# A change to a kernel

A Trainium2 kernel in raw Bass. Each change is traced through the code before it is run; then its result is given, and at the end why.

## The inputs

From the reference program:

~~~python
kernel_name = 'mk_metaformer_d4_conv_nhwc768_r4_90e6b5'
~~~

The reference program's inputs, by name, type and shape:

~~~text
x: float32 [1, 16, 16, 192]
L0_conv_wq: float32 [12, 16, 192]
L0_conv_bq: float32 [12, 16]
L0_conv_wk: float32 [12, 16, 192]
L0_conv_bk: float32 [12, 16]
L0_conv_wv: float32 [12, 16, 192]
L0_conv_bv: float32 [12, 16]
L0_conv_rel_pos_h: float32 [31, 16]
L0_conv_rel_pos_w: float32 [31, 16]
L0_conv_proj_w: float32 [192, 192]
L0_conv_proj_b: float32 [192]
L0_ffn_Wg: float32 [192, 8]
L0_ffn_W1: float32 [8, 192, 768]
L0_ffn_b1: float32 [8, 768]
L0_ffn_W2: float32 [8, 768, 192]
L0_ffn_b2: float32 [8, 192]
L1_conv_qkv_w: float32 [192, 576]
L1_conv_qkv_b: float32 [576]
L1_conv_proj_w: float32 [192, 192]
L1_conv_proj_b: float32 [192]
L1_conv_rel_pos_h: float32 [63, 16]
L1_conv_rel_pos_w: float32 [63, 16]
L1_ffn_Wr: float32 [192, 8]
L1_ffn_br: float32 [8]
L1_ffn_Wfc: float32 [8, 192, 768]
L1_ffn_bfc: float32 [8, 768]
L1_ffn_Wproj: float32 [8, 768, 192]
L1_ffn_bproj: float32 [8, 192]
L2_conv_qkv_w: float32 [192, 576]
L2_conv_qkv_b: float32 [576]
L2_conv_proj_w: float32 [192, 192]
L2_conv_proj_b: float32 [192]
L2_conv_rel_pos_h: float32 [63, 16]
L2_conv_rel_pos_w: float32 [63, 16]
L2_ffn_ln1_w: float32 [192]
L2_ffn_ln2_w: float32 [192]
L2_ffn_c_attn_w: float32 [576, 192]
L2_ffn_c_proj_w: float32 [192, 192]
L2_ffn_w_g: float32 [8, 192]
L2_ffn_c_fc: float32 [8, 192, 768]
L2_ffn_c_proj_e: float32 [8, 768, 192]
L3_conv_gate_w: float32 [8, 192]
L3_conv_w1: float32 [8, 768, 192]
L3_conv_b1: float32 [8, 768]
L3_conv_w2: float32 [8, 192, 768]
L3_conv_b2: float32 [8, 192]
L3_conv_ws1: float32 [768, 192]
L3_conv_bs1: float32 [768]
L3_conv_ws2: float32 [192, 768]
L3_conv_bs2: float32 [192]
L3_ffn_Wg_s: float32 [1, 192, 384]
L3_ffn_Wu_s: float32 [1, 192, 384]
L3_ffn_Wd_s: float32 [1, 384, 192]
L3_ffn_Wg_r: float32 [8, 192, 384]
L3_ffn_Wu_r: float32 [8, 192, 384]
L3_ffn_Wd_r: float32 [8, 384, 192]
L3_ffn_W_router: float32 [192, 8]
L3_ffn_expert_bias: float32 [8]
~~~

## The kernel

This version passes the check below. Parts that the changes do not touch are left out, as marked.

~~~python
from contextlib import ExitStack
import concourse.bass as bass
from concourse import mybir
F32 = mybir.dt.float32
F32R = mybir.dt.float32r
BF16 = mybir.dt.bfloat16
U32 = mybir.dt.uint32
ALU = mybir.AluOpType
ACT = mybir.ActivationFunctionType
AX = mybir.AxisListType
P = 128
SIDE = 16
T = SIDE * SIDE
TT = T // P
C = 192
KC = 2
CH = C // KC
CR = C - P
NH = 12
HD = C // NH
SLOT = 64
PAIRS = NH // 2
GROUPS = NH // 4
# ... lines 24 to 27 left out
E = 8
HB = 3
# ... lines 30 to 33 left out
CONST = {}
# ... lines 35 to 40 left out
ATTN = (dict(rel=True, eps=1e-6), dict(rel=True, eps=1e-6), dict(rel=True, eps=1e-6), dict(rel=False, eps=1e-5))
MOE = (
# ... lines 43 to 45 left out
    dict(n=9, act="gelu", b=True, rbias=False, over_all=False, cap=False, eps=1e-6),
# ... lines 47 to 53 stand in the diff
GROUP_KINDS = (("static",) * 2 + ("dynamic",) * 4, ("static",) * 2 + ("dynamic",) * 4, ("static",) * 4,
               ("shared",) * 2 + ("static",) * 2 + ("dynamic",) * 4, ("shared",) * 2 + ("static",) * 2 + ("dynamic",) * 4)
GROUP0 = [sum(len(kinds) for kinds in GROUP_KINDS[:m]) for m in range(6)]
SHARED = [kinds.count("shared") for kinds in GROUP_KINDS]
ROUTED = [len(kinds) - SHARED[m] for m, kinds in enumerate(GROUP_KINDS)]
ROUTED0 = [sum(ROUTED[:m]) for m in range(6)]
# ... lines 60 to 66 stand in the diff
CENTRED = (True, True, True, False, False)
FUNC = {"relu": ACT.Relu, "gelu_tanh": ACT.Gelu_apprx_tanh, "gelu": ACT.Gelu, "glu": ACT.Silu}
BLOCKS = (("attn", 0), ("moe", 0), ("attn", 1), ("moe", 1), ("attn", 2), ("attn", 3), ("moe", 2), ("moe", 3), ("moe", 4))
LN_WEIGHT = {("attn", 3): 0, ("moe", 2): 1}
LN_OF = {(kind, n): TT * (k + (2 if k >= BLOCKS.index(("attn", 3)) else 1)) for k, (kind, n) in enumerate(BLOCKS)}
def metaformer_kernel(nc, a, out):
    ctx = ExitStack()
    with ctx:
        def sb(name, shape, dt=F32):
            return ctx.enter_context(nc.sbuf_tensor(name, shape, dt))
        def sem(name):
            return ctx.enter_context(nc.semaphore(name))
        x = sb("x", [P, TT, C])
        tln = sb("tln", [P, TT, C])
        stats = {eps: sb(f"stats_{name}", [P, TT, 9]) for name, eps in (("a", 1e-6), ("b", 1e-5))}
# ... lines 82 to 95 stand in the diff
        qTs = stage1[0:CH, 0:512].rearrange("p (c t) -> p c t", c=KC)
        relall = stage1[:, 512:2000].rearrange("p (t r n) -> p t r n", t=TT, r=RELS)
# ... lines 98 to 116 stand in the diff
        v_st = sb("v_st", [P, TT, NH, 32])
# ... lines 118 to 122 left out
        xdT = qT[:, :, :].rearrange("p a t -> p (a t)").rearrange("p (c s) -> p c s", c=KC)
        comb = kT[:, :, :].rearrange("p a t -> p (a t)").rearrange("p (t s) -> p t s", t=TT)
        silu_g = q_st[:, 0].rearrange("p n s -> p (n s)")[:, 0:HB * P]
        disp = sb("disp", [P, TT, USED], F32R)
        xn_hi, xn_lo = sb("xn_hi", [P, TT, 2 * P], F32R), sb("xn_lo", [P, TT, 2 * P], F32R)
# ... lines 128 to 130 left out
        ylast = sb("ylast", [P, C])
# ... lines 132 to 138 stand in the diff
        many = sb("many", [E, E])
# ... lines 140 to 144 left out
        expl = sb("expl", [P, TT, E])
# ... lines 146 to 152 stand in the diff
        rden = sb("rden", [P, TT])
# ... lines 154 to 162 left out
        begun = sb("begun", [1, 16, E])
# ... lines 164 to 170 stand in the diff
        B_S, B_PT, B_O, B_PROJ = ((6, 7), (0, 1)), (2, 3), (4, 5, 4), (6, 7)
        B_LN, B_WARM, B_B1T = (7, 6), 0, 5
        B_HP, B_HT, B_TAIL, B_SUM = ((0, 1), (2, 3)), (5, 6), 7, 4
        B_XD, B_LAST, B_COUNT = (0, 1), (2, 3), 5
# ... lines 175 to 178 left out
        w1_in = [sem(f"expert_pair_w1_in{p}") for p in range(4)]
        w2_in = [sem(f"expert_pair_w2_in{p}") for p in range(4)]
        b1_in, b1_out, b1_row_in, lnm_in = sem("b1_in"), sem("b1_rows_out"), sem("b1_rows_in"), sem("lnm_in")
        sh_w1_in, sh_w2_in = sem("shared_w1_in"), sem("shared_w2_in")
# ... lines 183 to 188 left out
        var_ready, rstd_ready, xn_ready = sem("var_ready"), sem("rstd_ready"), sem("xn_ready")
# ... lines 190 to 196 left out
        v_psum, v_ready = sem("v_psum"), sem("v_ready")
# ... lines 198 to 203 left out
        o_psum, o_ready = sem("o_psum"), sem("o_ready")
# ... lines 205 to 210 stand in the diff
        blocks_ready, begun_psum, owner_ready = sem("overflow_blocks_ready"), sem("first_blocks_psum"), sem("block_owners_ready")
        ylast_clear, b2_in, tail_ready = sem("last_rows_cleared"), sem("b2_in"), sem("gate_columns_ready")
        xn_hi_ready, xn_lo_ready = sem("xn_high_ready"), sem("xn_low_ready")
# ... lines 214 to 216 left out
        xd_psum, xd_act, xd_dve = sem("static_tokens_psum"), sem("static_tokens_act"), sem("static_tokens_dve")
        xd2_psum, xd2_act, xd2_dve = sem("dynamic_tokens_psum"), sem("dynamic_tokens_act"), sem("dynamic_tokens_dve")
        w1c_act, w1c_pool, w1c_dve = sem("block_w1_copied_act"), sem("block_w1_copied_pool"), sem("block_w1_copied_dve")
        w2c_act, w2c_pool, w2c_dve = sem("block_w2_copied_act"), sem("block_w2_copied_pool"), sem("block_w2_copied_dve")
        hp_psum, hp_ready = sem("hidden_psum"), sem("hidden_ready")
# ... lines 222 to 226 left out
        def ln_bank(t, rows):
# ... lines 228 to 235 stand in the diff
# ... lines 236 to 238 left out
        def kT_copies(n, by_act):
# ... lines 240 to 251 stand in the diff
# ... lines 252 to 274 left out
        def _(sp):
            def load_w1(m, p):
# ... lines 277 to 284 left out
                else:
                    sp.dma_start(rw1[:, pair, 0:768], w[pair, :, 0:768].rearrange("e p n -> p e n")).then_inc(w1_in[p], 16)
                    if m == 4:
# ... lines 288 to 312 stand in the diff
                if i:
                    sp.dma_start(wqkv[0:CH, i % 2], a[f"A{i}_wqkv"]).then_inc(aw_in[i], 16)
# ... lines 315 to 342 left out
            for kind, n in BLOCKS:
                if kind == "attn":
# ... lines 345 to 362 left out
                    if n < 3:
                        for p in range(2 if n else 0, 4):
                            load_w1(n, p)
                        for p in range(4):
                            load_w2(n, p)
                    if n == 2:
                        for m in (3, 4):
                            load_small(m)
# ... lines 371 to 373 left out
                elif n < 2:
# ... lines 375 to 377 left out
                    if n == 0:
# ... lines 379 to 382 left out
                        sp.dma_start(lnm[0:CR, 1:2], a["lnw"][P - CH:CH, 1, 1:2], allow_slow_non_contiguous=True).then_inc(lnm_in, 16)
                        sp.dma_start(lnm[CR:P, 1:2], a["lnw"][P - CH:CH, 1, 1:2], allow_slow_non_contiguous=True).then_inc(lnm_in, 16)
                    done = DYN0[n + 1]
                    sp.wait_ge(w1c_act, done)
# ... lines 387 to 393 stand in the diff
                    sp.wait_ge(w2c_act, done)
# ... lines 395 to 422 left out
        def _(pool):
            def ln(n):
                pool.wait_ge(var_ready, TT * (n + 1))
                pool.tensor_tensor(rstd[:, :], moments[:, :, 1], minus_half[:, :], ALU.pow).then_inc(rstd_ready, 1)
# ... lines 427 to 446 left out
            def attn(n):
                for t in range(TT if n == 0 else 0):
                    pool.wait_ge(rel_in[t], 16)
# ... lines 450 to 458 stand in the diff
# ... lines 459 to 466 left out
            def slot_tables():
# ... lines 468 to 472 left out
                pool.tensor_scalar(many[:, :], consts[0:E, CONST["iota"]], 32.0, None, ALU.mult).then_inc(tables_ready, 1)
                for k in range(4):
                    pool.wait_ge(tables_ready, tables + 1 + k)
# ... lines 476 to 492 stand in the diff
# ... lines 493 to 507 left out
                def w1_copy(d):
                    if d:
                        pool.wait_ge(hp_psum, 2 * (GROUP0[m] + SHARED[m] + STATIC_GROUPS + d))
# ... lines 511 to 517 stand in the diff
# ... lines 518 to 533 left out
# ... lines 534 to 539 stand in the diff
            for kind, n in BLOCKS:
# ... lines 541 to 553 left out
        def _(act):
            def x_transposed(k, weight):
                kind, n = BLOCKS[k]
                act.wait_ge(xT_psum, TT * k + 1)
# ... lines 558 to 565 stand in the diff
                    ins = act.activation(xT[0:rows, :, 0:P], ln_bank(0, rows), ACT.Copy)
                ins.then_inc(xT_act, 1)
            def attn(n):
# ... lines 569 to 612 left out
                def turned(p):
                    act.wait_ge(pT_psum, n * PAIRS + p + 1)
                    act.activation(pT[:, p % 3, 0].rearrange("p h t -> p (h t)"), bank[B_PT[0]][:, :], ACT.Copy).then_inc(pT_act, 1)
                exps(0)
                exps(1)
# ... lines 618 to 639 stand in the diff
                n1, n2 = w1_width(m), a[f"M{m}_w2"].shape[2]
# ... lines 641 to 662 stand in the diff
                                   scale=rstd[:, t:t + 1] if CENTRED[m] and not cfg["rbias"] else 1.0).then_inc(expl_ready, 1)
# ... lines 664 to 682 left out
                def w1_copy(d):
                    if d:
                        act.wait_ge(hp_psum, 2 * (GROUP0[m] + sh + STATIC_GROUPS + d))
# ... lines 686 to 692 stand in the diff
# ... lines 693 to 733 left out
            for k, (kind, n) in enumerate(BLOCKS):
# ... lines 735 to 737 left out
                else:
# ... lines 739 to 746 stand in the diff
                if k == 0:
                    pe.wait_ge(ident_in, 16)
# ... lines 749 to 758 stand in the diff
# ... lines 759 to 762 left out
            def attn(n, k):
# ... lines 764 to 912 left out
                def scales(g):
                    if g == 0:
                        pe.wait_ge(v_ready, n + 1)
                    pe.wait_ge(rwide_ready, 4 * (GROUPS * n + g + 1))
                    if n == 0 and g == 0:
                        pe.wait_ge(b1T_ready, 2)
                    if g:
                        pe.wait_ge(o_ready, GROUPS * n + g)
                    for t in range(TT):
                        ins = pe.matmul(scales_bank(g)[:, t * P:(t + 1) * P], rwide[:, (GROUPS * n + g) % 2, t, :], ident, start=True, stop=True)
# ... lines 923 to 933 stand in the diff
# ... lines 934 to 951 left out
            def moe(m, k):
# ... lines 953 to 962 left out
                def router():
                    pe.wait_ge(mw_in[m], {0: 16, 1: 48, 2: 48, 3: 16, 4: 48}[m])
                    for t in range(TT):
# ... lines 966 to 969 left out
                        for c in range(KC):
                            rows = (P, CR)[c]
                            ins = pe.matmul(tail[:, RT + t * E:RT + (t + 1) * E], xT[0:rows, c, t * P:(t + 1) * P],
# ... lines 973 to 980 stand in the diff
# ... lines 981 to 990 left out
                def static_tokens():
# ... lines 992 to 994 left out
                    for t in range(TT):
                        pe.wait_ge(disp_ready, TT * m + t + 1)
                        for c in range(KC):
# ... lines 998 to 1004 stand in the diff
                def dynamic_tokens():
                    pe.wait_ge(glu_ready if glu else hp_ready, sh + 1 if glu else 2 * (GROUP0[m] + sh) + 2)
                    for t in range(TT):
# ... lines 1008 to 1014 stand in the diff
                def used(r, n):
                    return n - 1 if r == ROUTED[m] - 1 and not cfg["cap"] else n
                def up(g):
                    at = GROUP0[m] + g
                    kind, n = GROUP_KINDS[m][g], tiles(m, g)
# ... lines 1020 to 1031 stand in the diff
                        d = DYN0[m] + r - STATIC_GROUPS
                        if r == STATIC_GROUPS:
                            pe.wait_ge(xd2_act, OPEN[m] + 1)
                            pe.wait_ge(xd2_dve, OPEN[m] + 1)
# ... lines 1036 to 1070 stand in the diff
                    at = GROUP0[m] + g
# ... lines 1072 to 1159 left out
                for r in range(ROUTED[m]):
# ... lines 1161 to 1164 left out
                        add(r - 1)
# ... lines 1166 to 1171 stand in the diff
                    nln += 1
# ... lines 1173 to 1176 left out
        def _(dve):
            own = [0]
            def then(ins):
                own[0] += 1
# ... lines 1181 to 1187 stand in the diff
                    then(dve.bn_stats(stats[eps][:, t, 0:6], src[:, t, :]))
# ... lines 1189 to 1197 stand in the diff
                        dve.tensor_scalar(dst[:, t, 0:C], src[:, t, :], moments[:, t, 0:1], None, ALU.subtract).then_inc(xn_ready, 1)
                    return
                dve.wait_ge(rstd_ready, n + 1)
                for t in range(TT):
                    dve.tensor_scalar(dst[:, t, 0:C], src[:, t, :], moments[:, t, 0:1], rstd[:, t:t + 1], ALU.subtract, ALU.mult)\
                        .then_inc(xn_ready, 1)
            def x_transposed(k, weight):
                kind, n = BLOCKS[k]
                dve.wait_ge(xT_psum, TT * (k + 1))
# ... lines 1207 to 1214 stand in the diff
                    ins = dve.tensor_copy(xT[0:rows, :, P:T], ln_bank(1, rows))
                ins.then_inc(xT_dve, 1)
            def attn(n):
# ... lines 1218 to 1326 left out
                def scaled(g):
                    dve.wait_ge(scale_ready, GROUPS * n + g + 1)
                    dve.wait_ge(o_psum, GROUPS * n + g + 1)
# ... lines 1330 to 1339 stand in the diff
# ... lines 1340 to 1362 left out
            def moe(m):
                cfg = MOE[m]
                glu, sh, w, cap = cfg["act"] == "glu", SHARED[m], width(m), cfg["cap"]
# ... lines 1366 to 1386 stand in the diff
                if cfg["rbias"]:
# ... lines 1388 to 1427 left out
                def gate():
# ... lines 1429 to 1442 left out
                    if not cap:
                        then(dve.scalar_tensor_tensor(g2[:, :], csum[:, :], 1.0, rden[:, :], ALU.subtract, ALU.mult))
                        then(dve.scalar_tensor_tensor(g21[:, :], csum[:, :], 2.0, rden[:, :], ALU.subtract, ALU.mult))
# ... lines 1446 to 1454 stand in the diff
                    dve.wait_ge(begun_psum, OPEN[m] + 1)
# ... lines 1456 to 1484 left out
                def w1_copy(d, i):
                    if d:
                        dve.wait_ge(hp_psum, 2 * (GROUP0[m] + sh + STATIC_GROUPS + d))
# ... lines 1488 to 1494 stand in the diff
# ... lines 1495 to 1503 left out
                def combine_turned(r):
                    for t in range(TT):
                        dve.wait_ge(combT_psum, TT * (ROUTED0[m] + r) + t + 1)
                        dve.tensor_copy(combT[:, r % 2, t * P:(t + 1) * P], bank[B_HT[t]][:, CT]).then_inc(combT_ready, 1)
# ... lines 1508 to 1529 left out
                else:
# ... lines 1531 to 1541 left out
# ... lines 1542 to 1552 stand in the diff
# ... lines 1553 to 1580 left out
                for t in range(TT):
# ... lines 1582 to 1585 left out
                    else:
                        then(ins)
# ... lines 1588 to 1594 stand in the diff
            dve.wait_ge(x_in, 16)
            nln, at = 0, None
            for k, (kind, n) in enumerate(BLOCKS):
                if (kind, n) == ("attn", 3):
                    ln(nln, x, 1e-5, tln, src_at=at)
                    nln += 1
                    dve.wait_ge(xn_ready, 2 * nln)
                    ln(nln, tln, 1e-5)
# ... lines 1603 to 1609 stand in the diff
                at = (attn if kind == "attn" else moe)(n)
# ... lines 1611 to 1697 left out
~~~

## The check

Each version is built for the chip and then run in the instruction-level simulator with its race detector on. The run must end, and the outputs must be finite and agree with the reference within bounds. A version can fail by a data race, a semaphore race, a deadlock, NaN or inf, wrong values, a read of memory that it has not written, or a refusal by the build. The simulator fills memory that was never written with NaN and refuses most reads of bytes that still belong to an earlier tile.

## Change 1, to the kernel above

~~~diff
--- before.py
+++ after.py
@@ -47,7 +47,6 @@
     dict(n=9, act="glu", b=False, rbias=True, over_all=False, cap=False, eps=1e-5),
 )
 CHUNKS = 2 * HB
-ROWS = (P, CR + 1)
 SLOTS = 3 * T
 EARLY = SLOTS - 2 * T
 USED = SLOTS - 32
@@ -60,7 +59,11 @@
 DYN0 = [sum(kinds.count("dynamic") for kinds in GROUP_KINDS[:m]) for m in range(6)]
 OPEN = (0, 1, None, 2, 3)
 BIAS = (0, 1, None, 2, None)
-W1_LOADS = (2, 4, 8, 10, 15)
+BIASED = (0, 1, 3)
+W1_LOADS = (3, 6, 10, 13, 18)
+BIAS_PARTS = 3
+W1_WIDTH = 768 + 384
+BIAS_AT = slice(W1_WIDTH, W1_WIDTH + 384 // 2)
 STATIC_GROUPS = 2
 SUMS_OF = 1 + TT
 WARM_LN, WARM_ROUTER = 3, 4
@@ -82,14 +85,15 @@
         moments = sb("moments", [P, TT, 2])
         minus_half = sb("minus_half", [P, TT])
         rstd = sb("rstd", [P, TT])
-        xn = sb("xn", [P, TT, C + 1])
+        xn = sb("xn", [P, TT, C])
+        scaled_xn = sb("scaled_xn", [P, TT, C])
         xT = sb("xT", [P, KC, T])
         consts = sb("consts", [P, CONST_W])
         ident = consts[:, CONST["ident"]]
         warm = sb("warm", [P, T])
-        rw1 = sb("rw1", [P, E, KC * 768])
+        rw1 = sb("rw1", [P, E, BIAS_AT.stop])
         rw2 = sb("rw2", [P, E, CHUNKS * C])
-        sw1 = sb("sw1", [P, 4, KC * 768])
+        sw1 = sb("sw1", [P, 4, BIAS_AT.stop])
         sw2 = sb("sw2", [P, 4, CHUNKS * C])
         stage1 = sw1[:, :, :].rearrange("p k n -> p (k n)")
         stage2 = sw2[:, :, :].rearrange("p k n -> p (k n)")
@@ -98,19 +102,21 @@
         rel = stage1[:, 2000:2768].rearrange("p (t a r n) -> p t a r n", t=TT, a=2, r=SIDE)
         rwide = stage1[:, 2768:3280].rearrange("p (g t r) -> p g t r", g=2, t=TT)
         probs = stage1[:, 3280:5328].rearrange("p (q h t k) -> p q h t k", q=2, h=2, t=TT)
-        oT = stage1[:, 5328:6096].rearrange("p (g t) -> p g t", g=GROUPS)
+        oT = stage1[:, 512:1280].rearrange("p (g t) -> p g t", g=GROUPS)
         pT = stage2[:, 0:3072].rearrange("p (q t h k) -> p q t h k", q=3, t=TT, h=2)
         rscale = stage2[:, 3072:3584].rearrange("p (g t) -> p g t", g=2)
         xb = stage2[:, 3584:3968].rearrange("p (t c) -> p t c", t=TT)
         bq4 = stage2[:, 3968:4160]
-        b1 = stage2[:, 4416:4416 + 3 * 9 * CHUNKS].rearrange("p (i n) -> p i n", i=3)
+        b1 = sb("b1", [P, 3, 9 * CHUNKS])
+        b1_rest = sb("b1_rest", [P, 3, 9 * CHUNKS])
+        b1_parts = sb("b1_parts", [P, BIAS_PARTS, 3, 9 * CHUNKS], BF16)
         wqkv = sb("wqkv", [P, 2, KC, 3 * C])
         wproj = sb("wproj", [P, 2, GROUPS, C])
         bqkv = sb("bqkv", [P, 3 * C])
         bproj = sb("bproj", [P, C])
         bq_col = sb("bq_col", [CH, 3, KC])
         reltab = sb("reltab", [CH, RELH])
-        shw1 = wqkv[:, :, :, :].rearrange("p i c n -> p (i c n)")[:, 0:KC * 768]
+        shw1 = wqkv[:, :, :, :].rearrange("p i c n -> p (i c n)")[:, 0:BIAS_AT.stop]
         shw2 = wproj[:, :, :, :].rearrange("p i g n -> p (i g n)")
         q_st = sb("q_st", [P, TT, NH, SLOT])
         k_st = sb("k_st", [P, TT, NH, SLOT])
@@ -132,7 +138,8 @@
         combT = sb("combT", [P, 2, T])
         wr = sb("wr", [P, 5, KC, E])
         rbias = sb("rbias", [P, 2, TT, E])
-        b1T = sb("b1T", [9 * CHUNKS, 3, P])
+        b1T = sb("b1T", [9 * CHUNKS, BIAS_PARTS, P], BF16)
+        one_rows = sb("one_rows", [P, P], BF16)
         lnw = sb("lnw", [CH, 2, KC])
         lnm = sb("lnm", [P, KC])
         later = sb("later", [P, SLOTS - EARLY])
@@ -146,7 +153,7 @@
         hits = sb("hits", [P, TT, 2, E])
         first = hits[:, :, 0]
         sel = sb("sel", [P, TT, E], BF16)
-        counting = sb("counting", [P, 2, P], BF16)
+        counting = sb("counting", [P, 3, P], BF16)
         chosen = sb("chosen", [P, TT, E])
         den = sb("den", [P, TT])
         csum = sb("csum", [P, TT])
@@ -164,7 +171,7 @@
         owner = sb("owner", [1, 16], U32)
         gates = sb("gates", [P, TT, E + 1])
         scratch = nc.dram_tensor("rel_scratch", [3, T, RELW], F32, kind="Internal").ap()
-        b1_rows = nc.dram_tensor("b1_rows", [3, 9 * CHUNKS, P], F32, kind="Internal").ap()
+        b1_rows = nc.dram_tensor("b1_rows", [3, BIAS_PARTS, 9 * CHUNKS, P], BF16, kind="Internal").ap()
         bank = [ctx.enter_context(nc.psum_tensor(f"bank{i}", [P, 512], F32)) for i in range(8)]
         B_QT0, B_QK, B_REL, B_V = (0, 2), (1, 2), (3, 4, 5, 6), (7, 5, 5, 5)
         B_KT, B_QT_FIRST, B_QT_SECOND, B_QT_REST = (0, 1, 2), 3, (0, 1), 4
@@ -205,6 +212,8 @@
         proj_psum = sem("proj_psum")
         tables_ready, pad_ready, thirds_ready = sem("slot_tables_ready"), sem("weight_rows_cleared"), sem("lnm_cleared")
         b1T_psum, b1T_ready = sem("b1T_psum"), sem("b1T_ready")
+        b1_clear = sem("b1_unused_columns_cleared")
+        b1_split, one_rows_ready, scaled_ready = sem("b1_parts_ready"), sem("one_rows_ready"), sem("scaled_tokens_ready")
         r_psum, negm_ready, expl_ready = sem("router_psum"), sem("neg_logit_max_ready"), sem("exp_logits_ready")
         sel_ready, pos_psum, gates_ready = sem("selection_ready"), sem("positions_psum"), sem("gates_ready")
         counting_ready, count_psum = sem("counting_tables_ready"), sem("counts_psum")
@@ -228,8 +237,9 @@
             return bank[B_LN[t]][0:rows, 0:KC * P].rearrange("p (k n) -> p k n", k=KC)
         def keys_of(n, t):
             return (t + 1) * P if n == 3 else T
-        def b1_row(m, e, e_end):
-            return b1_rows[BIAS[m]:BIAS[m] + 1, e * CHUNKS:e_end * CHUNKS, :].rearrange("a (e c) n -> a e (c n)", c=CHUNKS)
+        def b1_row(m, b, e, e_end):
+            rows = b1_rows[BIAS[m], :, e * CHUNKS:e_end * CHUNKS, :]
+            return rows.rearrange("p (e b c) n -> p b e (c n)", b=2, c=HB)[:, b]
         def scores_bank(p, h):
             return bank[B_S[p % 2][h]][:, :].rearrange("p (t k) -> p t k", t=TT)
         def scales_bank(g):
@@ -240,12 +250,8 @@
             return 3 + (2 if by_act else 1) * n
         def width(m):
             return CAP if MOE[m]["cap"] else 32
-        def split_rows(m):
-            return not MOE[m]["b"]
-        def rows_of(m, c):
-            return P if c == 0 or split_rows(m) else CR + 1
         def w1_width(m):
-            return 768 + 384 if split_rows(m) else 2 * 768
+            return BIAS_AT.stop if MOE[m]["b"] else W1_WIDTH
         def tiles(m, g):
             kind = GROUP_KINDS[m][g]
             return 1 if kind == "shared" else P // width(m)
@@ -288,25 +294,35 @@
                         for e in range(2 * p, 2 * p + 2):
                             load_halves(rw1[:, e, 768:1152], w[e], w1_in[p])
                     else:
-                        sp.dma_start(rw1[0:CR, pair, 768:2 * 768], w[pair, 0:CR, 768:2 * 768].rearrange("e p n -> p e n")).then_inc(w1_in[p], 16)
+                        for b in range(2):
+                            at = 768 + b * 384
+                            sp.dma_start(rw1[b * CR:(b + 1) * CR, pair, 768:1152], w[pair, 0:CR, at:at + 384].rearrange("e p n -> p e n"))\
+                                .then_inc(w1_in[p], 16)
             def load_halves(to, w, landed):
                 for b in range(2):
-                    half = w[0:CR, 768:2 * 768].rearrange("p (h u n) -> p u h n", h=HB, u=2)[:, b]
-                    sp.dma_start(to[b * CR:(b + 1) * CR].rearrange("p (h n) -> p h n", h=HB), half).then_inc(landed, 16)
+                    sp.dma_start(to[b * CR:(b + 1) * CR].rearrange("p (h n) -> p h n", h=HB), interleaved(w, b)).then_inc(landed, 16)
+            def interleaved(w, b):
+                return w[0:CR, 768:2 * 768].rearrange("p (h u n) -> p u h n", h=HB, u=2)[:, b]
             def load_w2(m, p):
                 pair, n2 = slice(2 * p, 2 * p + 2), a[f"M{m}_w2"].shape[2]
                 sp.dma_start(rw2[:, pair, 0:n2], a[f"M{m}_w2"][pair].rearrange("e p n -> p e n")).then_inc(w2_in[p], 16)
             def load_b1_rows(m):
-                sp.dma_start(rw1[CR:CR + 1, :, 768:2 * 768], b1_row(m, 0, E)).then_inc(b1_row_in, 16)
+                sp.wait_ge(b1_out, 16 * (BIAS[m] + 1))
+                for b in range(2):
+                    sp.dma_start(rw1[b * CR:b * CR + BIAS_PARTS, :, BIAS_AT].bitcast(BF16), b1_row(m, b, 0, E)).then_inc(b1_row_in, 16)
             def load_shared(m):
                 w = a[f"M{m}_w1"]
                 sp.dma_start(shw1[:, 0:768], w[E:E + 1, :, 0:768].rearrange("a p n -> (a p) n")).then_inc(sh_w1_in, 16)
-                if split_rows(m):
-                    load_halves(shw1[:, 768:1152], w[E], sh_w1_in)
-                else:
-                    sp.dma_start(shw1[0:CR, 768:2 * 768], w[E:E + 1, 0:CR, 768:2 * 768].rearrange("a p n -> (a p) n")).then_inc(sh_w1_in, 16)
-                if MOE[m]["b"]:
-                    sp.dma_start(shw1[CR:CR + 1, 768:2 * 768], b1_row(m, E, E + 1).rearrange("a e n -> a (e n)")).then_inc(sh_w1_in, 16)
+                for b in range(2):
+                    rows = slice(b * CR, (b + 1) * CR)
+                    if MOE[m]["act"] == "glu":
+                        to, half = shw1[rows, 768:1152].rearrange("p (h n) -> p h n", h=HB), interleaved(w[E], b)
+                    else:
+                        to, half = shw1[rows, 768:1152], w[E, 0:CR, 768 + b * 384:768 + (b + 1) * 384]
+                    sp.dma_start(to, half).then_inc(sh_w1_in, 16)
+                    if MOE[m]["b"]:
+                        sp.dma_start(shw1[b * CR:b * CR + BIAS_PARTS, BIAS_AT].bitcast(BF16), b1_row(m, b, E, E + 1).rearrange("p e n -> p (e n)"))\
+                            .then_inc(sh_w1_in, 16)
                 n2 = a[f"M{m}_w2"].shape[2]
                 sp.dma_start(shw2[:, 0:n2], a[f"M{m}_w2"][E:E + 1].rearrange("a p n -> (a p) n")).then_inc(sh_w2_in, 16)
             def load_attn(i):
@@ -387,7 +403,6 @@
                     sp.wait_ge(w1c_pool, done)
                     sp.wait_ge(w1c_dve, 2 * done - n - 1)
                     if n == 0:
-                        sp.wait_ge(b1_out, 32)
                         load_b1_rows(1)
                     for p in range(2):
                         load_w1(n + 1, p)
@@ -450,9 +465,16 @@
                     pool.tensor_copy(q_st[:, t, :, HD:HD + SIDE], rel[:, t, 0].rearrange("p r n -> p n r")).then_inc(q_rel_pool, 1)
                 if n == 0:
                     pool.wait_ge(q_rel_pool, TT)
-                    for e in range(E):
-                        pool.memset(rw1[CR:P, e, 768:2 * 768], 0.0).then_inc(pad_ready, 1)
-                        pool.wait_ge(pad_ready, e + 1)
+                    pool.memset(rw1[:, :, BIAS_AT], 0.0).then_inc(pad_ready, 1)
+                    pool.wait_ge(b1_clear, 1)
+                    pool.wait_ge(b1_in, 48)
+                    pool.tensor_copy(b1_parts[:, 0], b1[:, :, :]).then_inc(b1_split, 1)
+                    pool.wait_ge(b1_split, 1)
+                    pool.tensor_tensor(b1_rest[:, :, :], b1[:, :, :], b1_parts[:, 0], ALU.subtract).then_inc(b1_split, 1)
+                    pool.wait_ge(b1_split, 2)
+                    pool.tensor_copy(b1_parts[:, 1], b1_rest[:, :, :]).then_inc(b1_split, 1)
+                    pool.wait_ge(b1_split, 3)
+                    pool.tensor_tensor(b1_parts[:, 2], b1_rest[:, :, :], b1_parts[:, 1], ALU.subtract).then_inc(b1_split, 1)
                 if not ATTN[n]["rel"]:
                     pool.wait_ge(qT_psum, 4 * n)
                     pool.memset(q_st[:, :, :, HD:HD + 2 * SIDE], 0.0).then_inc(q_clear, 1)
@@ -476,17 +498,19 @@
                     pool.tensor_scalar(block_id[:, 4 * k:4 * k + 4], consts[0:1, CONST["iota"]][:, 0:4], 4.0, float(k), ALU.mult, ALU.add)\
                         .then_inc(tables_ready, 1)
             def low_halves(m):
+                tokens = xn
+                if CENTRED[m]:
+                    tokens = scaled_xn
+                    for t in range(TT):
+                        pool.tensor_scalar(tokens[:, t, :], xn[:, t, :], rstd[:, t:t + 1], None, ALU.mult).then_inc(scaled_ready, 1)
+                    pool.wait_ge(scaled_ready, TT * (m + 1))
                 pool.wait_ge(xn_hi_ready, m + 1)
-                ends = ((0, C + 1),)
-                if split_rows(m):
-                    ends = ((0, C), (C, 2 * P))
-                for first, end in ends:
+                for first, end in ((0, C), (C, 2 * P)):
                     at = min(first, P)
-                    ins = pool.tensor_tensor(xn_lo[:, :, first:end], xn[:, :, at:at + end - first], xn_hi[:, :, first:end].bitcast(F32), ALU.subtract)
+                    ins = pool.tensor_tensor(xn_lo[:, :, first:end], tokens[:, :, at:at + end - first], xn_hi[:, :, first:end].bitcast(F32), ALU.subtract)
                 ins.then_inc(xn_lo_ready, 1)
             def moe(m):
-                if not CENTRED[m]:
-                    low_halves(m)
+                low_halves(m)
                 pool.wait_ge(gates_ready, m + 1)
                 places = width(m) * E
                 for t in range(TT):
@@ -511,7 +535,8 @@
                     else:
                         for p in range(4):
                             pool.wait_ge(w1_in[p], 16 * W1_LOADS[m])
-                        pool.wait_ge(b1_row_in, 16 * (OPEN[m] + 1 if MOE[m]["b"] else 3))
+                        if MOE[m]["b"]:
+                            pool.wait_ge(b1_row_in, 32 * (OPEN[m] + 1))
                     pool.tensor_copy(sw1[:, 1, 0:n1], rw1[:, bass.ds(ids[d], 1), 0:n1].rearrange("p a n -> p (a n)")).then_inc(w1c_pool, 1)
                 def w2_copy(d):
                     if d:
@@ -534,6 +559,7 @@
                 w2_copy(3)
             pool.tensor_copy(counting[:, 0], consts[:, CONST["earlier"]]).then_inc(counting_ready, 1)
             pool.tensor_copy(counting[:, 1], consts[:, CONST["ones"]]).then_inc(counting_ready, 1)
+            pool.tensor_copy(counting[:, 2], ident).then_inc(counting_ready, 1)
             slot_tables()
             pool.wait_ge(tables_ready, 13)
             nln = 1
@@ -558,8 +584,8 @@
                 if weight is not None:
                     act.wait_ge(lnm_in, 80)
                     for c in range(KC):
-                        rows = rows_of(n, c) if kind == "moe" else CH
-                        by = lnm[0:rows, c:c + 1] if kind == "moe" else lnw[:, weight, c:c + 1]
+                        rows = P if kind == "moe" else CH
+                        by = lnm[:, c:c + 1] if kind == "moe" else lnw[:, weight, c:c + 1]
                         ins = act.activation(xT[0:rows, c, 0:P], ln_bank(0, rows)[:, c], ACT.Copy, scale=by)
                 else:
                     rows = P if kind == "moe" else CH
@@ -618,22 +644,27 @@
                 last_queries()
                 turned(0)
                 exps(2)
+                if n < 3:
+                    rows = MOE[BIASED[n]]["n"] * CHUNKS
+                    act.wait_ge(b1T_ready, n + 1)
+                    act.dma_start(b1_rows[n, :, 0:rows, :].rearrange("p r n -> r p n"), b1T[0:rows]).then_inc(b1_out, 16)
                 turned(1)
                 exps(3)
                 scales(0)
                 turned(2)
                 exps(4)
                 turned(3)
+                if n == 0:
+                    act.wait_ge(pad_ready, 1)
+                    act.wait_ge(b1_out, 16)
+                    for b in range(2):
+                        act.dma_start(rw1[b * CR:b * CR + BIAS_PARTS, :, BIAS_AT].bitcast(BF16), b1_row(0, b, 0, E)).then_inc(b1_row_in, 16)
                 exps(5, 0)
                 turned(4)
                 exps(5, 1)
                 scales(1)
                 turned(5)
                 scales(2)
-                if n == 0:
-                    act.wait_ge(b1T_ready, 2)
-                    act.dma_start(b1_rows[:, 0:E * CHUNKS].rearrange("i r n -> r i n"), b1T[0:E * CHUNKS]).then_inc(b1_out, 16)
-                    act.dma_start(b1_rows[2, E * CHUNKS:], b1T[E * CHUNKS:, 2]).then_inc(b1_out, 16)
             def moe(m):
                 cfg = MOE[m]
                 glu, sh = cfg["act"] == "glu", SHARED[m]
@@ -641,22 +672,14 @@
                 act.wait_ge(xn_ready, LN_OF[("moe", m)])
                 if CENTRED[m]:
                     act.wait_ge(rstd_ready, LN_OF[("moe", m)] // TT)
-                    if m == 0:
-                        act.activation(xn_hi[:, :, C:C + 1], xn[:, :, C:], ACT.Copy)
-                    for t in range(TT):
-                        ins = act.activation(xn_hi[:, t, 0:C], xn[:, t, 0:C], ACT.Copy, scale=rstd[:, t:t + 1])
-                        if split_rows(m):
-                            ins = act.activation(xn_hi[:, t, C:], xn[:, t, P:C], ACT.Copy, scale=rstd[:, t:t + 1])
+                    for t in range(TT):
+                        by = rstd[:, t:t + 1]
+                        act.activation(xn_hi[:, t, 0:C], xn[:, t, :], ACT.Copy, scale=by)
+                        ins = act.activation(xn_hi[:, t, C:], xn[:, t, P:C], ACT.Copy, scale=by)
                     ins.then_inc(xn_hi_ready, 1)
-                elif split_rows(m):
-                    act.activation(xn_hi[:, :, 0:C], xn[:, :, 0:C], ACT.Copy)
+                else:
+                    act.activation(xn_hi[:, :, 0:C], xn[:, :, :], ACT.Copy)
                     act.activation(xn_hi[:, :, C:], xn[:, :, P:C], ACT.Copy).then_inc(xn_hi_ready, 1)
-                else:
-                    act.activation(xn_hi[:, :, 0:C + 1], xn[:, :, :], ACT.Copy).then_inc(xn_hi_ready, 1)
-                if m == 0:
-                    act.wait_ge(b1_out, 32)
-                    act.wait_ge(pad_ready, E)
-                    act.dma_start(rw1[CR:CR + 1, :, 768:2 * 768], b1_row(0, 0, E)).then_inc(b1_row_in, 16)
                 act.wait_ge(negm_ready, m + 1)
                 for t in range(TT):
                     act.activation(expl[:, t, :], logits[:, t, :], ACT.Exp, bias=nmax_l[:, t:t + 1],
@@ -686,7 +709,8 @@
                     else:
                         for p in range(4):
                             act.wait_ge(w1_in[p], 16 * W1_LOADS[m])
-                        act.wait_ge(b1_row_in, 16 * (OPEN[m] + 1 if cfg["b"] else 3))
+                        if cfg["b"]:
+                            act.wait_ge(b1_row_in, 32 * (OPEN[m] + 1))
                     act.activation(sw1[:, 0, 0:n1], rw1[:, bass.ds(ids[d], 1), 0:n1].rearrange("p a n -> p (a n)"), ACT.Copy).then_inc(w1c_act, 1)
                 def w2_copy(d):
                     if d:
@@ -739,8 +763,8 @@
                     moe(n)
         @block.tensor
         def _(pe):
-            def columns(of, m, t, c):
-                return of[:, t, c * P:c * P + rows_of(m, c)]
+            def columns(of, t, c):
+                return of[:, t, c * P:(c + 1) * P]
             def x_transposed(k, n):
                 moe_next = BLOCKS[k][0] == "moe"
                 stay_warm(13 if BLOCKS[k] == ("attn", 3) else 5 if not moe_next or BLOCKS[k][1] > 2 else WARM_LN)
@@ -749,10 +773,9 @@
                 for t in range(TT):
                     pe.wait_ge(xn_ready, 2 * n + t + 1)
                     for c in range(KC):
-                        at, rows = (c * P, (P, CR + 1)[c]) if moe_next else (c * CH, CH)
-                        if BLOCKS[k] == ("moe", 4) and c:
+                        at, rows = (c * P, (P, CR)[c]) if moe_next else (c * CH, CH)
+                        if moe_next and SHARED[BLOCKS[k][1]] and c:
                             pe.matmul(bank[B_LN[t]][CR:P, P:2 * P], xn[:, t, P:C], ident, start=True, stop=True)
-                            rows = CR
                         ins = pe.transpose(bank[B_LN[t]][0:rows, c * P:(c + 1) * P], xn[:, t, at:at + rows], ident)
                     ins.then_inc(xT_psum, 1)
                 if not moe_next:
@@ -923,11 +946,12 @@
                     ins.then_inc(scale_psum, 1)
                 pe.wait_ge(kT_act, kT_copies(n, True))
                 pe.wait_ge(kT_dve, kT_copies(n, False))
-                if n == 0:
-                    pe.wait_ge(b1_in, 48)
-                    for i in range(3):
-                        rows = MOE[(0, 1, 3)[i]]["n"] * CHUNKS
-                        ins = pe.transpose(bank[B_B1T][0:rows, i * P:(i + 1) * P], b1[:, i, 0:rows], ident)
+                if n < 3:
+                    rows = MOE[BIASED[n]]["n"] * CHUNKS
+                    pe.wait_ge(counting_ready, 3)
+                    pe.wait_ge(b1_split, 4)
+                    for part in range(BIAS_PARTS):
+                        ins = pe.matmul(bank[B_B1T][0:rows, part * P:(part + 1) * P], b1_parts[:, part, n, 0:rows], counting[:, 2], start=True, stop=True)
                     ins.then_inc(b1T_psum, 1)
                 stay_warm(3, B_PT[0])
                 probs_transposed(0)
@@ -973,8 +997,6 @@
                                             wr[0:rows, m, c, :], start=(c == 0), stop=(c == KC - 1))
                     ins.then_inc(r_psum, 1)
                 def positions():
-                    if m == 0:
-                        pe.wait_ge(counting_ready, 2)
                     pe.wait_ge(sel_ready, m + 1)
                     earlier, ones = counting[:, 0], counting[:, 1]
                     pe.matmul(tail[:, RT + 16:RT + 16 + E], earlier, sel[:, 0, :], start=True, stop=True)
@@ -998,7 +1020,7 @@
                             for q, part in enumerate((xn_hi, xn_lo)):
                                 if t == 0 and c == 0 and q == 1:
                                     pe.wait_ge(xn_lo_ready, m + 1)
-                                ins = pe.matmul(bank[B_XD[c]][0:rows_of(m, c), 0:slots], columns(part, m, t, c), disp[:, t, 0:slots],
+                                ins = pe.matmul(bank[B_XD[c]][:, 0:slots], columns(part, t, c), disp[:, t, 0:slots],
                                                 start=(t == 0 and q == 0), stop=(t == TT - 1 and q == 1))
                             if t == TT - 1:
                                 ins.then_inc(xd_psum, 1)
@@ -1008,7 +1030,7 @@
                         pe.wait_ge(disp2_ready, TT * OPEN[m] + t + 1)
                         for c in range(KC):
                             for q, part in enumerate((xn_hi, xn_lo)):
-                                ins = pe.matmul(bank[B_XD[c]][0:rows_of(m, c), 0:USED - EARLY], columns(part, m, t, c), disp[:, t, EARLY:],
+                                ins = pe.matmul(bank[B_XD[c]][:, 0:USED - EARLY], columns(part, t, c), disp[:, t, EARLY:],
                                                 start=(t == 0 and q == 0), stop=(t == TT - 1 and q == 1))
                             if t == TT - 1:
                                 ins.then_inc(xd2_psum, 1)
@@ -1020,12 +1042,12 @@
                     r = g - sh
                     if kind == "shared":
                         if g == 0:
-                            pe.wait_ge(sh_w1_in, {3: 48, 4: 96}[m])
+                            pe.wait_ge(sh_w1_in, {3: 80, 4: 128}[m])
                     elif kind == "static":
                         if r == 0:
                             pe.wait_ge(xd_act, m + 1)
-                            if not cfg["cap"]:
-                                pe.wait_ge(b1_row_in, 16 * (OPEN[m] + 1 if cfg["b"] else 3))
+                            if cfg["b"]:
+                                pe.wait_ge(b1_row_in, 32 * (OPEN[m] + 1))
                         for p in range(r * n // 2, (r + 1) * n // 2):
                             pe.wait_ge(w1_in[p], 16 * W1_LOADS[m])
                     else:
@@ -1036,35 +1058,32 @@
                         pe.wait_ge(w1c_act, d + 1)
                         pe.wait_ge(w1c_pool, d + 1)
                         pe.wait_ge(w1c_dve, 2 * (d + 1) - OPEN[m] - (r == ROUTED[m] - 1))
-                    def piece(b, c, i):
-                        rows = slice(b * CR, (b + 1) * CR) if c and split_rows(m) else slice(0, rows_of(m, c))
-                        if kind == "shared":
-                            weights, tokens = shw1, xT[rows, c, g * P:(g + 1) * P]
-                        else:
-                            weights = rw1[:, r * n + i] if kind == "static" else sw1[:, i]
-                            tokens = xdT[rows, c, r * P + i * w:r * P + (i + 1) * w]
-                        to = bank[B_HP[at % 2][b]][i * P // n:(i + 1) * P // n, 0:384]
-                        if c and split_rows(m):
-                            weights = weights[rows, 768:1152]
-                        elif glu:
-                            weights = weights[rows, 0:768].rearrange("p (h u n) -> p u h n", h=HB, u=2)[:, b]
-                            to = to.rearrange("p (h n) -> p h n", h=HB)
-                        else:
-                            weights = weights[rows, c * 768 + b * 384:c * 768 + (b + 1) * 384]
-                        return pe.matmul(to, tokens, weights, start=(c == 0), stop=(c == KC - 1))
+                    def half_of(b, i):
+                        return bank[B_HP[at % 2][b]][i * P // n:(i + 1) * P // n, 0:384]
+                    def weights_of(i):
+                        return shw1 if kind == "shared" else rw1[:, r * n + i] if kind == "static" else sw1[:, i]
+                    def tokens_of(rows, c, i):
+                        return xT[rows, c, g * P:(g + 1) * P] if kind == "shared" else xdT[rows, c, r * P + i * w:r * P + (i + 1) * w]
                     for b in range(2):
                         for i in range(used(r, n)):
-                            ins = piece(b, 0, i)
+                            to, weights = half_of(b, i), weights_of(i)[:, b * 384:(b + 1) * 384]
+                            if glu:
+                                to = to.rearrange("p (h n) -> p h n", h=HB)
+                                weights = weights_of(i)[:, 0:768].rearrange("p (h u n) -> p u h n", h=HB, u=2)[:, b]
+                            pe.matmul(to, tokens_of(slice(0, P), 0, i), weights, start=True, stop=False)
                         if b == 0 and kind == "static" and r == 0:
                             pe.wait_ge(xd_dve, m + 1)
-                        if not split_rows(m):
-                            for i in range(used(r, n)):
-                                ins = piece(b, 1, i)
-                            ins.then_inc(hp_psum, 1)
-                    if split_rows(m):
+                    for i in range(used(r, n)):
+                        for b in range(2):
+                            rows = slice(b * CR, (b + 1) * CR)
+                            ins = pe.matmul(half_of(b, i), tokens_of(rows, 1, i), weights_of(i)[rows, 768:W1_WIDTH], start=False, stop=not cfg["b"])
+                            if i == used(r, n) - 1 and not cfg["b"]:
+                                ins.then_inc(hp_psum, 1)
+                    if cfg["b"]:
                         for i in range(used(r, n)):
                             for b in range(2):
-                                ins = piece(b, 1, i)
+                                rows = slice(b * CR, b * CR + (BIAS_PARTS if kind == "shared" else CR))
+                                ins = pe.matmul(half_of(b, i), one_rows[rows, 0:P // n], weights_of(i)[rows, BIAS_AT].bitcast(BF16), start=False, stop=True)
                                 if i == used(r, n) - 1:
                                     ins.then_inc(hp_psum, 1)
                 def turn(g):
@@ -1166,6 +1185,7 @@
                     down(sh + r)
                 add(ROUTED[m] - 1)
             pe.wait_ge(warm_ready, 1)
+            pe.wait_ge(one_rows_ready, 2)
             nln = 0
             for k, (kind, n) in enumerate(BLOCKS):
                 if (kind, n) == ("attn", 3):
@@ -1181,7 +1201,7 @@
                 ins.then_inc(dve_own, 1)
             def settle():
                 dve.wait_ge(dve_own, own[0])
-            def ln(n, src, eps, dst=xn, src_at=None, first=0, ones_column=None, centred=False):
+            def ln(n, src, eps, dst=xn, src_at=None, first=0, centred=False):
                 for t in range(first, TT):
                     if src_at is not None:
                         dve.wait_ge(dve_own, src_at[t])
@@ -1189,9 +1209,6 @@
                 settle()
                 for t in range(TT):
                     dve.bn_aggr(moments[:, t, :], stats[eps][:, t, :]).then_inc(var_ready, 1)
-                if ones_column is not None:
-                    then(dve.memset(xn[:, :, C:], ones_column))
-                    settle()
                 if centred:
                     dve.wait_ge(var_ready, TT * (n + 1))
                     for t in range(TT):
@@ -1207,8 +1224,8 @@
                 if weight is not None:
                     dve.wait_ge(lnm_in, 80)
                     for c in range(KC):
-                        rows = rows_of(n, c) if kind == "moe" else CH
-                        by = lnm[0:rows, c:c + 1] if kind == "moe" else lnw[:, weight, c:c + 1]
+                        rows = P if kind == "moe" else CH
+                        by = lnm[:, c:c + 1] if kind == "moe" else lnw[:, weight, c:c + 1]
                         ins = dve.tensor_scalar(xT[0:rows, c, P:T], ln_bank(1, rows)[:, c], by, None, ALU.mult)
                 else:
                     rows = P if kind == "moe" else CH
@@ -1330,10 +1347,12 @@
                     dve.tensor_tensor(oT[:, g, :], bank[B_O[g]][:, 0:T], rscale[:, (GROUPS * n + g) % 2, :], ALU.mult).then_inc(o_ready, 1)
                 row_max(0)
                 row_max(1)
-                if n == 0:
-                    dve.wait_ge(b1T_psum, 1)
-                    dve.tensor_copy(b1T[0:E * CHUNKS, 0:2].rearrange("p i n -> p (i n)"), bank[B_B1T][0:E * CHUNKS, 0:2 * P]).then_inc(b1T_ready, 1)
-                    dve.tensor_copy(b1T[:, 2], bank[B_B1T][0:9 * CHUNKS, 2 * P:3 * P]).then_inc(b1T_ready, 1)
+                if n < 3:
+                    rows = MOE[BIASED[n]]["n"] * CHUNKS
+                    dve.wait_ge(b1T_psum, n + 1)
+                    if n:
+                        dve.wait_ge(b1_out, 16 * n)
+                    dve.tensor_copy(b1T[0:rows].rearrange("p i n -> p (i n)"), bank[B_B1T][0:rows, 0:BIAS_PARTS * P]).then_inc(b1T_ready, 1)
                 recip(0)
                 turned(0)
                 recip(1)
@@ -1366,21 +1385,6 @@
                 n1, n2 = w1_width(m), a[f"M{m}_w2"].shape[2]
                 iota = consts[:, CONST["iota"]]
                 tail = bank[B_TAIL]
-                def low_halves():
-                    dve.wait_ge(rstd_ready, LN_OF[("moe", m)] // TT)
-                    dve.wait_ge(xn_hi_ready, m + 1)
-                    if m == 0:
-                        then(dve.tensor_tensor(xn_lo[:, :, C:C + 1], xn[:, :, C:], xn_hi[:, :, C:C + 1].bitcast(F32), ALU.subtract))
-                    for t in range(TT):
-                        for first_column, end in ((0, C), (C, 2 * P)) if split_rows(m) else ((0, C),):
-                            at = min(first_column, P)
-                            ins = dve.scalar_tensor_tensor(xn_lo[:, t, first_column:end], xn[:, t, at:at + end - first_column], rstd[:, t:t + 1],
-                                                           xn_hi[:, t, first_column:end].bitcast(F32), ALU.mult, ALU.subtract)
-                            if t < TT - 1 or end < (2 * P if split_rows(m) else C):
-                                then(ins)
-                    ins.then_inc(xn_lo_ready, 1)
-                if CENTRED[m]:
-                    low_halves()
                 dve.wait_ge(r_psum, m + 1)
                 lp = tail[:, RT:RT + TT * E].rearrange("p (t e) -> p t e", t=TT)
                 scores = lp
@@ -1446,9 +1450,9 @@
                 def static_tokens():
                     dve.wait_ge(xd_psum, 2 * m + 2)
                     slots = 2 * T if cap else T
-                    to, of = xdT[0:rows_of(m, 1), 1, 0:slots], bank[B_XD[1]][0:rows_of(m, 1), 0:slots]
+                    to, of = xdT[:, 1, 0:slots], bank[B_XD[1]][:, 0:slots]
                     if cap:
-                        dve.tensor_scalar(to, of, lnm[0:rows_of(m, 1), 1:2], None, ALU.mult).then_inc(xd_dve, 1)
+                        dve.tensor_scalar(to, of, lnm[:, 1:2], None, ALU.mult).then_inc(xd_dve, 1)
                     else:
                         dve.tensor_copy(to, of).then_inc(xd_dve, 1)
                 def dynamic_dispatch():
@@ -1488,7 +1492,8 @@
                     else:
                         for p in range(4):
                             dve.wait_ge(w1_in[p], 16 * W1_LOADS[m])
-                        dve.wait_ge(b1_row_in, 16 * (OPEN[m] + 1 if cfg["b"] else 3))
+                        if cfg["b"]:
+                            dve.wait_ge(b1_row_in, 32 * (OPEN[m] + 1))
                     dve.tensor_copy(sw1[:, 2 + i, 0:n1], rw1[:, bass.ds(ids[4 * i + d], 1), 0:n1].rearrange("p a n -> p (a n)")).then_inc(w1c_dve, 1)
                 def w2_copy(d, i):
                     if d:
@@ -1542,11 +1547,11 @@
                     ids = (*ids2, *ids3)
                     if glu:
                         glu_hidden(sh)
+                    combine_turned(0)
                     w1_copy(0, 0)
-                    combine_turned(0)
                     w1_copy(0, 1)
                     dve.wait_ge(xd2_psum, 2 * OPEN[m] + 2)
-                    dve.tensor_copy(xdT[0:rows_of(m, 1), 1, EARLY:USED], bank[B_XD[1]][0:rows_of(m, 1), 0:USED - EARLY]).then_inc(xd2_dve, 1)
+                    dve.tensor_copy(xdT[:, 1, EARLY:USED], bank[B_XD[1]][:, 0:USED - EARLY]).then_inc(xd2_dve, 1)
                     turned(0)
                     if glu:
                         glu_hidden(sh + 1)
@@ -1588,7 +1593,11 @@
                 at = [own[0] - 1, own[0]]
                 return at
             dve.memset(warm[:, :], 1.0).then_inc(warm_ready, 1)
-            then(dve.memset(xn[:, :, C:], 1.0))
+            then(dve.memset(one_rows[:, :], 0.0))
+            settle()
+            for b in range(2):
+                dve.memset(one_rows[b * CR:b * CR + BIAS_PARTS, :], 1.0).then_inc(one_rows_ready, 1)
+            dve.memset(b1[:, 0:2, E * CHUNKS:], 0.0).then_inc(b1_clear, 1)
             for eps, part in stats.items():
                 then(dve.memset(part[:, :, 6:8], 0.0))
                 then(dve.memset(part[:, :, 8:9], C * eps))
@@ -1603,7 +1612,7 @@
                 elif (kind, n) == ("moe", 2):
                     ln(nln, tln, 1e-5, src_at=at, centred=CENTRED[n])
                 else:
-                    ln(nln, x, (ATTN if kind == "attn" else MOE)[n]["eps"], src_at=at, ones_column=0.0 if (kind, n) == ("moe", 4) else None,
+                    ln(nln, x, (ATTN if kind == "attn" else MOE)[n]["eps"], src_at=at,
                        centred=kind == "moe" and CENTRED[n])
                 nln += 1
                 x_transposed(k, LN_WEIGHT.get((kind, n)))
~~~

### Trace

**Step 1. The hunks, in order.**
- Constants: `ROWS` goes; `W1_LOADS = (3, 6, 10, 13, 18)`; `W1_WIDTH` = 1152; `BIAS_AT` = 1152:1344.
- Buffers: `xn` loses a column; new `scaled_xn`, `b1`, `b1_rest`, `b1_parts`, `one_rows`. `rw1`, `sw1` and `shw1` become 1344 wide, `oT` moves to `stage1[512:1280]`, `b1T` becomes BF16, and `counting` gains a slot. `b1_rows` becomes BF16 with a part axis.
- Semaphores: `b1_clear`, `b1_split`, `one_rows_ready`, `scaled_ready`.
- SP: second weight halves go to partitions 0:64 and 64:128. `load_b1_rows` gains a `b1_out` wait and now has two DMAs, and `load_shared` gains DMAs.
- Pool: bias split in attn 0; `low_halves(m)` for every m, with scaled tokens.
- ACT: `b1_rows` stores in attn 0..2; row load in attn 0; new `xn_hi` writes.
- PE: bias turned by matmul in attn 0..2; bias matmuls with `one_rows`; the `counting_ready` wait moves.
- DVE: `low_halves` goes; `b1T` copy for n < 3; new memsets; `combine_turned(0)` moves ahead of a copy.

**Step 2. Space and views.** `rw1` saves 8·192·4 = 6144 bytes, `sw1` 3072, `b1T` 768. Additions are `scaled_xn` 1536, `b1` 648, `b1_rest` 648, `b1_parts` 972, `one_rows` 256, `counting` 256. The total falls. `stage1` is 4·1344 = 5376 columns and `probs` ends at 5328, so the view fits.

**Step 3. Does the moved `oT` (512:1280) hit `relall` (512:2000)?** `oT` is written in `scaled(g)`, after the scores. `relall` feeds the relative terms inside those scores, so its use precedes them by data flow. The lines that store `relall` are left out. Nothing printed shows a clash.

**Step 4. Load counts.** A plain m gives one DMA for columns 0:768 and two for the halves: 3, then 6. m = 2 keeps its 4: 10. m = 3 adds 3: 13. m = 4 adds 1 + 2·2 = 5: 18. Shared, m = 3: 1 + 2·(1 + 1) = 5, giving 80. Shared, m = 4 adds 1 + 2 = 3, giving 128. Both agree with `{3: 80, 4: 128}`. `b1_row_in` rises by 32 per biased m against `32 * (OPEN[m] + 1)`, which holds for 0, 1 and 3.

**Step 5. Bias matmuls.** Are unused rows finite? `pool.memset(rw1[:, :, BIAS_AT], 0.0)` clears every row, ACT waits `pad_ready` 1, and three rows per half are then loaded. `one_rows` is zeroed, settled, then three rows per half are set to one; PE waits `one_rows_ready` 2. The shared kind reads only three rows. Operands start at partitions 0 and 64, BF16 on both sides, into fp32 PSUM. The group opens with `start=True` on `c == 0` over the same columns, and the later matmuls add.

**Step 6. The split on Pool.** It waits `b1_clear` 1 and `b1_in` 48, and each operation waits the previous value of `b1_split` (1, 2, 3). PE waits 4. Identity slot `counting[:, 2]` is the third increment, and PE waits 3. `positions` no longer waits, but PE has already passed 3 in attn 0. In attn 1 and 2 the DVE waits `b1_out` 16·n before overwriting `b1T`, so the previous store has finished reading.

**Step 7. `load_b1_rows(1)` on SP.** It waits `b1_out >= 16 * (1 + 1)` = 32. The first 16 come from attn 0; the next 16 from ACT's store inside attn 1, after `exps(2)`. The call stands in SP's moe 0 turn, before SP's attn 1 turn. Formerly 32 was reached wholly in attn 0. SP is therefore held until ACT is well inside attn 1. If SP also carries attn 1's relative-term DMAs, those scores never come, and SP, PE and ACT wait on each other. The branch that would tell (lines 345 to 362) is left out, so a deadlock is likely but not shown by printed lines.

**Step 8. Pool `low_halves`, m = 0.** The new first instructions are `pool.tensor_scalar(tokens[:, t, :], xn[:, t, :], rstd[:, t:t + 1], None, ALU.mult)`, before `pool.wait_ge(xn_hi_ready, m + 1)`. What orders them after the writer of `xn`?

The writer is the DVE's `dve.tensor_scalar(dst[:, t, 0:C], src[:, t, :], moments[:, t, 0:1], None, ALU.subtract).then_inc(xn_ready, 1)`. Pool's printed waits before the read are `pool.wait_ge(var_ready, TT * (n + 1))`, which is 4 for the second norm, then the `pow`, then `low_halves(m)` as the first line of `moe`.

`var_ready` is incremented by `bn_aggr`. The DVE waits that same 4 before it begins subtracting, so both engines leave the one wait together. For t = 0, Pool needs one two-column `pow` and then reads `xn[:, 0, :]` while the DVE writes it. For t = 1, the DVE's write comes even later.

Before the change Pool's first touch of `xn` followed `xn_hi_ready`, and ACT reached that after `xn_ready`. The removed DVE version read `xn` on the engine that wrote it and waited `rstd_ready`. The new reads stand above `xn_hi_ready`, and `scaled_ready` orders only Pool's own later subtraction.

**Step 9. The second operand.** `rstd` is written by `pool.tensor_tensor(rstd[:, :], ..., ALU.pow).then_inc(rstd_ready, 1)` and read by the next Pool instruction as a scalar. No `rstd_ready` wait is printed on Pool. The cores keep their own partitions, so the Trainium skill's GPSIMD reference warns of stale reads only across cores. This is a lesser doubt beside `xn`.

**Step 10. Could an unseen line close step 8?** The Pool loop over `BLOCKS` (541 to 553) is partly left out, and it could hold an `xn_ready` wait. The earlier form of `low_halves` had no use for one there, and the change adds none. The architecture overview in the Trainium skill says engines run in parallel and synchronise only through semaphores; no printed semaphore links the two accesses. Had stale bytes been read, m = 0 would scale the previous norm's tokens, finite but wrong.

**Step 11. Remaining places.** ACT's new `xn_hi` copies follow `xn_ready` and `rstd_ready`. `combine_turned(0)` waits its own `combT_psum`. Transposes to 64 rows leave `bank[B_LN]` rows 64:128 to older contents; non-shared biased blocks take tokens from `xdT`, not those rows of `xT`, so that closes on values.

**Step 12. Weighing.** The unordered read of `xn` by Pool occurs in moe 0 on every schedule. The SP hold of step 7 would bite only later, in attn 1, and rests on unseen lines. The forecast is that the race detector reports Pool's read of `xn` against the DVE's write first, with a deadlock as the next most likely result.

Verdict before the run: it fails with a data race (chance of passing: 8 in 100).

### Result

The version deadlocked.

~~~text
DeadlockException: Deadlock detected!
simulate(): machine quiescent with 31 timeline(s) still parked — deadlock:
  core 0 I-1016: parked on SemWait { wait: SyncWait { sync_type: semaphore, id: 170, ant_name: Some("o_scales_psum"), wait_mode: sem_ge_imm, wait_value: Some(1), wait_reg: None }, receive_overhead_ns: 8 }
  core 0 I-2179: parked on SemWait { wait: SyncWait { sync_type: semaphore, id: 182, ant_name: Some("b1T_ready"), wait_mode: sem_ge_imm, wait_value: Some(2), wait_reg: None }, receive_overhead_ns: 29 }
[cut]
~~~

## Trying a fix

The printed part of the message shows one instruction parked on `o_scales_psum` at 1 and another on `b1T_ready` at 2; the rest is cut. In attn 0 the PE's `scales(0)` holds `pe.wait_ge(b1T_ready, 2)` before its matmuls. The two DVE copies that gave 2 became one per block for `n < 3`, so attn 0 gives only 1. The second needs attn 1, behind that wait. The repair counts `n + 1` in all three blocks that reuse the bank.

The same move leaves `load_b1_rows(1)` waiting for 32 in moe 0's turn, though attn 1 supplies it (step 7, likely a deadlock); `load_shared` reads rows that now need 48; and step 8's unordered `xn` read on Pool stands.

~~~diff
--- before.py
+++ after.py
@@ -312,4 +312,6 @@
                     sp.dma_start(rw1[b * CR:b * CR + BIAS_PARTS, :, BIAS_AT].bitcast(BF16), b1_row(m, b, 0, E)).then_inc(b1_row_in, 16)
             def load_shared(m):
+                if MOE[m]["b"]:
+                    sp.wait_ge(b1_out, 16 * (BIAS[m] + 1))
                 w = a[f"M{m}_w1"]
                 sp.dma_start(shw1[:, 0:768], w[E:E + 1, :, 0:768].rearrange("a p n -> (a p) n")).then_inc(sh_w1_in, 16)
@@ -382,4 +384,6 @@
                         for p in range(4):
                             load_w2(n, p)
+                    if n == 1:
+                        load_b1_rows(1)
                     if n == 2:
                         for m in (3, 4):
@@ -403,6 +407,4 @@
                     sp.wait_ge(w1c_pool, done)
                     sp.wait_ge(w1c_dve, 2 * done - n - 1)
-                    if n == 0:
-                        load_b1_rows(1)
                     for p in range(2):
                         load_w1(n + 1, p)
@@ -502,4 +504,6 @@
                 if CENTRED[m]:
                     tokens = scaled_xn
+                    pool.wait_ge(xn_ready, LN_OF[("moe", m)])
+                    pool.wait_ge(rstd_ready, LN_OF[("moe", m)] // TT)
                     for t in range(TT):
                         pool.tensor_scalar(tokens[:, t, :], xn[:, t, :], rstd[:, t:t + 1], None, ALU.mult).then_inc(scaled_ready, 1)
@@ -938,6 +942,6 @@
                         pe.wait_ge(v_ready, n + 1)
                     pe.wait_ge(rwide_ready, 4 * (GROUPS * n + g + 1))
-                    if n == 0 and g == 0:
-                        pe.wait_ge(b1T_ready, 2)
+                    if n < 3 and g == 0:
+                        pe.wait_ge(b1T_ready, n + 1)
                     if g:
                         pe.wait_ge(o_ready, GROUPS * n + g)
~~~

One DVE copy per biased block now meets a wait of `n + 1`, so attn 0 can go on. The SP reaches its wait for 32 only after attn 1's weight loads, and Pool reads `xn` after the same `xn_ready` count that ACT uses. No buffer grows. The main risk is bank 5: `B_V` names it for attn 1 to 3, and the bias matmuls now write it in attn 1 and 2 before the printed `v_ready` wait. Left-out lines decide whether that races. Chance of passing: 57 in 100.

The patched version failed with a data race.

~~~text
RaceCondition: Single-core race (core 0)
READ(rstd) without proper synchronization with prior op WRITE(rstd) which is Pool instruction #54, but this READ is only synchronized with Pool instructions through #53.
Prior Instruction I-360 :  PL TensorTensor wait:S[var_ready]>=4 out=[dt.float32@rstd_set:[[2, 128], [1, 2]]] in=[dt.float32@moments_set+1:[[4, 128], [2, 2]], dt.float32@minus_half_set:[[2, 128], [1, 2]]] op=AluOpType.pow  update:S[rstd_ready]++1
Current Instruction I-5115 : DVE TensorScalarPtr wait:S[dve_own]>=17 out=[dt.float32@nmax_l_set:[[2, 128], [1, 2]]] in=[dt.float32@top8_set:[[16, 128], [8, 2]], -1, dt.float32@rstd_set:[[2, 128], [1, 2]]] op0=AluOpType.mult reverse0=False op1=AluOpType.mult reverse1=False apply_transpose=False is_tensor_scalar_addr=False is_scalar_tensor_tensor=True is_tensor_tensor_scan=False negate_second_output=False  update:S[neg_logit_max_ready]++1
~~~

### A second try, on top of the first

The first fault is gone: attn 0 finishes, and the run stops at a race that the deadlock hid. In moe 0 the DVE's I-5115 reads `rstd` for `nmax_l`, having seen Pool only through #53; Pool #54 is I-360, the `pow` that writes `rstd` and raises `rstd_ready`. For a centred block `ln` returns before its own `rstd_ready` wait. The removed DVE `low_halves` held the wait that covered this read, so change 1 dropped it. It belongs before the logits are scaled, with ACT's count. The same kind of lost order shows at the bias matmuls: in attn 1 and 2 they write bank 5, which `B_V` also names, while `v_ready` is waited for only later, in `scales(0)`. That wait is wanted ahead of them too.

~~~diff
--- before.py
+++ after.py
@@ -955,4 +955,6 @@
                     pe.wait_ge(counting_ready, 3)
                     pe.wait_ge(b1_split, 4)
+                    if n:
+                        pe.wait_ge(v_ready, n + 1)
                     for part in range(BIAS_PARTS):
                         ins = pe.matmul(bank[B_B1T][0:rows, part * P:(part + 1) * P], b1_parts[:, part, n, 0:rows], counting[:, 2], start=True, stop=True)
@@ -1390,4 +1392,6 @@
                 iota = consts[:, CONST["iota"]]
                 tail = bank[B_TAIL]
+                if CENTRED[m]:
+                    dve.wait_ge(rstd_ready, LN_OF[("moe", m)] // TT)
                 dve.wait_ge(r_psum, m + 1)
                 lp = tail[:, RT:RT + TT * E].rearrange("p (t e) -> p t e", t=TT)
~~~

The DVE waits for the count that I-360 raises, 2 in moe 0, and Pool reaches it without the router, so no cycle arises. The earlier PE wait closes bank 5 provided the values' copy stands ahead of the DVE's `b1T_psum` wait, which is likely; were it behind, attn 1 would deadlock. Blocks after moe 0 have not run yet, so left-out users of the row loads may still show another fault. Chance of passing: 66 in 100.

The patched version passed the check.

The pass confirms the `b1T_ready` count and the DVE's `rstd_ready` wait, and shows that the `v_ready` wait can be met; the patched version was not run on a chip. At bank 5 the change did not lose an order, as the second try puts it: it put a new write there, since the bias was formerly turned in attn 0 alone. No run tested alone the moved `load_b1_rows(1)`, the `b1_out` wait in `load_shared`, Pool's two waits or the PE's `v_ready` wait; the first and last rest on guesses at left-out lines. Given up are the bias rows' place in moe 0's turn and some possible overlap on PE and Pool.

## Why change 1 failed

The first rule is that a wait must be reachable by increments that do not themselves stand behind it. It follows from the code's order and counts. Before the change both `b1T` copies stood in attn 0, ahead of everything that the PE's wait held back. A chip, not run, would hang too: the hang guide names unsatisfiable semaphore waits as a cause.

The second rule is that an engine that reads another engine's result must be ordered after its write, for instance by a wait on it or by a chain of waits through other engines. Engines are ordered through semaphores alone, as the Trainium skill's architecture overview says. Before the change the `rstd_ready` wait at the head of the DVE's `low_halves` served its own use of `rstd` and, by program order, every later read in that block. Moving `low_halves` to Pool took the wait away and left the `nmax_l` read behind.

The trace in hindsight. Step 6 failed. It followed `b1T` through `b1_out` and `counting_ready` but never counted `b1T_ready`. The diff removes two `.then_inc(b1T_ready, 1)` and adds one, while `pe.wait_ge(b1T_ready, 2)` is printed and unchanged.

Step 8 saw that the removed DVE `low_halves` waited `rstd_ready`, but did not ask which later DVE reads had relied on that wait. Step 9's doubt concerns Pool's own read of `rstd`, which is a different place from the race that the first try uncovered.

Step 12 ranked the `xn` read of moe 0 first, though the stall comes earlier, in attn 0. By the printed lines that read was unordered, but both tries ran with waits added there, so no run shows whether it would have been reported. The SP hold of step 7 is likewise unproved, since the call was moved before attn 1 was reached.

Step 6 also did not check the bank. `B_B1T` is 5, and `B_V`, which appears to be indexed by attention block, is 5 for attn 1 and 2, where the new matmuls also write. The patched version adds a wait there, so whether left-out lines already ordered it is not shown.

To carry over. When a change spreads a one-time signal over several blocks or merges its increments, list every wait on that semaphore, including those in unchanged lines, and compare each value with the increments that can be made without that wait having passed. When it removes a wait, list every later read or write that the wait had covered, on that engine and on engines ordered through it.
